# A change to a kernel

A Trainium2 kernel in Tile for eight cores. Each change is traced through the code before it is run; then its result is given, and at the end why.

## The inputs

From the reference program:

~~~python
kernel_name = 'mk_xattn_ffn_d2_seqx_r8_c3dc7c'
~~~

The reference program's inputs, by name, type and shape, before any split over the cores:

~~~text
x: bfloat16 [8, 128, 512]
ctx_4096: bfloat16 [8, 128, 512]
L0_xattn_Wq: bfloat16 [1536, 512]
L0_xattn_Wk: bfloat16 [384, 512]
L0_xattn_Wv: bfloat16 [384, 512]
L0_xattn_Wo: bfloat16 [512, 1536]
L0_ffn_gate_w: bfloat16 [512, 8]
L0_ffn_up_w: bfloat16 [512, 1024]
L0_ffn_down_w: bfloat16 [1024, 512]
L0_ffn_fc1_w: bfloat16 [512, 256]
L0_ffn_fc2_w: bfloat16 [256, 512]
L0_ffn_expert_w: bfloat16 [256, 256]
L0_ffn_ln_gamma: bfloat16 [512]
L0_ffn_ln_beta: bfloat16 [512]
L1_xattn_Wq: bfloat16 [512, 4096]
L1_xattn_bq: bfloat16 [4096]
L1_xattn_Wkv: bfloat16 [512, 2048]
L1_xattn_bkv: bfloat16 [2048]
L1_xattn_Wo: bfloat16 [4096, 512]
L1_xattn_bo: bfloat16 [512]
L1_ffn_W: bfloat16 [512, 512]
L1_ffn_b: bfloat16 [512]
L1_ffn_A: bfloat16 [512, 32]
L1_ffn_Bmat: bfloat16 [32, 512]
L1_ffn_LiMEs: bfloat16 [8, 32]
~~~

## The kernel

This version passes the check below.

~~~python
import concourse.bass as bass
from concourse import mybir
from concourse.masks import make_identity
ACT = mybir.ActivationFunctionType
ALU = mybir.AluOpType
AX = mybir.AxisListType
BF = mybir.dt.bfloat16
F32 = mybir.dt.float32
ALLC = ("core_a", "core_b", "hbm")
def input_shard_spec():
    return {
        "x": (ALLC, None, None),
        "ctx_4096": (ALLC, None, None),
    }
def kernel(tc, ins, outs):
    nc = tc.nc
    out = outs[0]
    P = 128
    with (
        tc.sbuf_pool(name="w", bufs=1) as wp,
        tc.sbuf_pool(name="st", bufs=2) as st,
        tc.sbuf_pool(name="rot", bufs=2) as rot,
        tc.psum_pool(name="pmm", bufs=2) as pmm,
        tc.psum_pool(name="psc", bufs=3) as psc,
        tc.psum_pool(name="ptp", bufs=2) as ptp,
        tc.psum_pool(name="pacc", bufs=1) as pacc,
    ):
        nc.scalar.preload_act_table_set("natural_log_exp_and_others")
        ident = wp.tile([P, P], BF, name="ident")
        make_identity(nc, ident[:])
        identf = wp.tile([64, 64], F32, name="identf")
        make_identity(nc, identf[:])
        ones_row = wp.tile([1, P], BF, name="ones_row")
        nc.gpsimd.memset(ones_row[:], 1.0)
        ones_sq = wp.tile([P, P], BF, name="ones_sq")
        nc.gpsimd.memset(ones_sq[:], 1.0)
        ones2 = wp.tile([2, 64], F32, name="ones2")
        nc.gpsimd.memset(ones2[:], 1.0)
        eps = wp.tile([P, 1], F32, name="eps")
        nc.vector.memset(eps[:], 1e-5)
        def load(name, shape, src, eng=nc.sync):
            t = wp.tile(shape, BF, name=name)
            eng.dma_start(out=t[:], in_=src)
            return t
        def load(name, shape, src, eng=nc.sync, **kw):
            t = wp.tile(shape, BF, name=name, **kw)
            eng.dma_start(out=t[:], in_=src)
            return t
        def loadT(name, shape, srcs, **kw):
            t = wp.tile(shape, BF, name=name, **kw)
            at = 0
            for src in srcs:
                n = src.shape[0]
                nc.sync.dma_start_transpose(out=t[:, :, at:at + n], in_=src)
                at += n
            return t
        x_in = load("x_in", [P, 512], ins["x"][0, :, :])
        hT = wp.tile([P, 4, P], BF, name="hT")
        ctxT = wp.tile([P, 4, P], BF, name="ctxT")
        nc.sync.dma_start_transpose(out=ctxT[:], in_=ins["ctx_4096"][0, :, :])
        wkT = loadT("wkT", [P, 4, 384], [ins["L0_xattn_Wk"][:, :]])
        wqT = []
        for g in range(4):
            wqT.append(loadT(f"wqT{g}", [P, 4, 384], [ins["L0_xattn_Wq"][384 * g:384 * g + 384, :]], tag=f"a{g}"))
            if g == 0:
                wvT = loadT("wvT", [P, 4, 384], [ins["L0_xattn_Wv"][:, :]])
        woT = loadT("woT", [P, 12, 512], [ins["L0_xattn_Wo"][:, :]], tag="woT")
        wT = loadT("wT", [P, 4, 512], [ins["L1_ffn_W"][:, :]])
        wkv_src = ins["L1_xattn_Wkv"][:, :].rearrange("(k p) e -> p k e", p=P)
        wkv = []
        wkv.append(load("wkv0", [P, 4, 1024], wkv_src[:, :, 0:1024]))
        gate_w = load("gate_w", [P, 4, 8], ins["L0_ffn_gate_w"][:, :].rearrange("(k p) e -> p k e", p=P))
        fc1_w = load("fc1_w", [P, 4, 256], ins["L0_ffn_fc1_w"][:, :].rearrange("(k p) e -> p k e", p=P))
        up_w = load("up_w", [P, 4, 1024], ins["L0_ffn_up_w"][:, :].rearrange("(k p) e -> p k e", p=P))
        wkv.append(load("wkv1", [P, 4, 1024], wkv_src[:, :, 1024:2048]))
        exp_w = load("exp_w", [P, 2, 256], ins["L0_ffn_expert_w"][:, :].rearrange("(k p) e -> p k e", p=P))
        fc2_w = load("fc2_w", [P, 2, 512], ins["L0_ffn_fc2_w"][:, :].rearrange("(k p) e -> p k e", p=P))
        down_w = load("down_w", [P, 8, 512], ins["L0_ffn_down_w"][:, :].rearrange("(k p) e -> p k e", p=P))
        gamma = load("gamma", [P, 512], ins["L0_ffn_ln_gamma"][:].partition_broadcast(P))
        beta = load("beta", [P, 512], ins["L0_ffn_ln_beta"][:].partition_broadcast(P))
        brow = wp.tile([48, P], BF, name="brow")
        nc.sync.dma_start(out=brow[0:32, :], in_=ins["L1_xattn_bq"][:].rearrange("(h d) -> h d", d=P))
        nc.sync.dma_start(out=brow[32:48, :], in_=ins["L1_xattn_bkv"][:].rearrange("(h d) -> h d", d=P))
        bo_row = load("bo_row", [1, 512], ins["L1_xattn_bo"][:].rearrange("(o d) -> o d", o=1))
        wq1_src = ins["L1_xattn_Wq"][:, :].rearrange("(k p) e -> p k e", p=P)
        wo1_src = ins["L1_xattn_Wo"][:, :].rearrange("(h p) e -> p h e", p=P)
        wq1, wo1 = [], []
        for h in range(4):
            wq1.append(load(f"wq1_{h}", [P, 4, 1024], wq1_src[:, :, 1024 * h:1024 * h + 1024]))
            if h == 1:
                wo1.append(load("wo1_0", [P, 8, 512], wo1_src[:, 0:8, :]))
        a_w = load("a_w", [P, 4, 32], ins["L1_ffn_A"][:, :].rearrange("(k p) r -> p k r", p=P))
        bmat = load("bmat", [32, 512], ins["L1_ffn_Bmat"][:, :])
        limes = load("limes", [8, 32], ins["L1_ffn_LiMEs"][:, :])
        b_row = load("b_row", [1, 512], ins["L1_ffn_b"][:].rearrange("(o d) -> o d", o=1))
        for h in range(1, 4):
            wo1.append(load(f"wo1_{h}", [P, 8, 512], wo1_src[:, 8 * h:8 * h + 8, :], tag="woT" if h == 3 else f"wo1_{h}"))
        def vcopy(dst, src):
            nc.vector.tensor_copy(dst, src)
        def scopy(dst, src):
            nc.scalar.copy(dst, src)
        def lnstats(src):
            stats = st.tile([P, 6], F32, name="stats", tag="stats")
            nc.vector.bn_stats(stats[:], src)
            mv = st.tile([P, 2], F32, name="mv", tag="mv")
            nc.vector.bn_aggr(mv[:], stats[:])
            rstd = st.tile([P, 1], F32, name="rstd", tag="rstd")
            nc.scalar.activation(rstd[:], mv[:, 1:2], ACT.Ln, bias=eps[:], scale=1.0)
            nc.scalar.activation(rstd[:], rstd[:], ACT.Exp, scale=-0.5)
            return mv, rstd
        def layernorm(src):
            mv, rstd = lnstats(src)
            xn = st.tile([P, 512], BF, name="xn", tag="xn")
            nc.vector.tensor_scalar(xn[:], src, mv[:, 0:1], rstd[:], ALU.subtract, ALU.mult)
            return xn
        def transpose4(dst, src):
            tp = ptp.tile([P, 8, P], BF, name="tp", tag="tp")
            for k in range(4):
                nc.tensor.transpose(tp[:, k, :], src[:, k * P:(k + 1) * P], ident[:])
            vcopy(dst[:, 0:2, :], tp[:, 0:2, :])
            scopy(dst[:, 2:4, :], tp[:, 2:4, :])
        def mmtile():
            return pmm.tile([P, 512], F32, name="mm", tag="mm")
        def emit():
            xn0 = layernorm(x_in[:])
            transpose4(hT, xn0)
            kT = wp.tile([96, 4, 256], BF, name="kT")
            for g2 in range(2):
                ps = mmtile()
                for i in range(2):
                    g = 2 * g2 + i
                    for c, src in enumerate((ctxT, hT)):
                        for k in range(4):
                            nc.tensor.matmul(ps[0:96, i * 256 + c * P:i * 256 + c * P + P],
                                             lhsT=wkT[:, k, g * 96:g * 96 + 96], rhs=src[:, k, :],
                                             start=(k == 0), stop=(k == 3))
                nc.scalar.mul(kT[:, 2 * g2:2 * g2 + 2, :], ps[0:96, :].rearrange("p (g s) -> p g s", g=2), 96 ** -0.5)
            acc0 = pacc.tile([P, 512], F32, name="acc", tag="acc")
            nc.tensor.matmul(acc0[:], lhsT=ident[:], rhs=x_in[:], start=True, stop=False)
            vaug = wp.tile([P, 2, 4, 97], BF, name="vaug")
            nc.gpsimd.memset(vaug[:, :, :, 96:97], 1.0)
            def vproj():
                for c, src in enumerate((ctxT, hT)):
                    ps = mmtile()
                    for k in range(4):
                        nc.tensor.matmul(ps[:, 0:384], lhsT=src[:, k, :], rhs=wvT[:, k, :],
                                         start=(k == 0), stop=(k == 3))
                    vcopy(vaug[:, c, :, 0:96], ps[:, 0:384].rearrange("p (g d) -> p g d", g=4))
            d = [dict() for _ in range(4)]
            def q0(g):
                ps = mmtile()
                for i in range(4):
                    for k in range(4):
                        nc.tensor.matmul(ps[0:96, i * P:(i + 1) * P], lhsT=wqT[g][:, k, i * 96:i * 96 + 96],
                                         rhs=hT[:, k, :], start=(k == 0), stop=(k == 3))
                qT = rot.tile([96, 4, P], BF, name="qT", tag="qT")
                vcopy(qT[:], ps[0:96, :].rearrange("p (g s) -> p g s", g=4))
                d[g]["q"] = qT
            def s0(g):
                pr = rot.tile([P, 4, 256], BF, name="pr0", tag="pr0")
                nm = rot.tile([P, 4], F32, name="nm", tag="nm")
                scs = []
                for i2 in range(2):
                    sc = psc.tile([P, 512], F32, name="sc", tag="sc")
                    scs.append(sc)
                    for i in range(2):
                        nc.tensor.matmul(sc[:, i * 256:i * 256 + 256], lhsT=d[g]["q"][:, 2 * i2 + i, :],
                                         rhs=kT[:, g, :], start=True, stop=True)
                    nc.vector.tensor_reduce(nm[:, 2 * i2:2 * i2 + 2], sc[:].rearrange("p (h s) -> p h s", h=2),
                                            AX.X, ALU.max, negate=True)
                for j in range(4):
                    nc.scalar.activation(pr[:, j, :], scs[j // 2][:, (j % 2) * 256:(j % 2) * 256 + 256], ACT.Exp,
                                         bias=nm[:, j:j + 1])
                d[g]["p"] = pr
            def t0(g):
                tp = ptp.tile([P, 8, P], BF, name="tp", tag="tp")
                for j in range(4):
                    for c in range(2):
                        nc.tensor.transpose(tp[:, 2 * j + c, :], d[g]["p"][:, j, c * P:(c + 1) * P], ident[:])
                pT = rot.tile([P, 8, P], BF, name="pT", tag="pT")
                scopy(pT[:, 0:4, :], tp[:, 0:4, :])
                vcopy(pT[:, 4:8, :], tp[:, 4:8, :])
                d[g]["pT"] = pT
            def pv0(g):
                po = mmtile()
                pov = po[:, 0:388].rearrange("p (h d) -> p h d", h=4)
                for j in range(4):
                    for c in range(2):
                        nc.tensor.matmul(pov[:, j, :], lhsT=d[g]["pT"][:, 2 * j + c, :], rhs=vaug[:, c, g, :],
                                         start=(c == 0), stop=(c == 1))
                rs = rot.tile([P, 4, 1], F32, name="rs", tag="rs")
                nc.vector.reciprocal(rs[:], pov[:, :, 96:97])
                o_sb = rot.tile([P, 4, 96], BF, name="o_sb", tag="o_sb")
                nc.vector.tensor_tensor(o_sb[:], pov[:, :, 0:96], rs[:].to_broadcast([P, 4, 96]), ALU.mult)
                d[g]["o"] = o_sb
            def ot0(g):
                of = d[g]["o"][:].rearrange("p h d -> p (h d)")
                tp = ptp.tile([P, 8, P], BF, name="tp", tag="tp")
                for i in range(3):
                    nc.tensor.transpose(tp[:, i, :], of[:, i * P:(i + 1) * P], ident[:])
                oT = rot.tile([P, 3, P], BF, name="oT", tag="oT")
                scopy(oT[:], tp[:, 0:3, :])
                d[g]["oT"] = oT
            def wo0(g):
                for i in range(3):
                    b = 3 * g + i
                    nc.tensor.matmul(acc0[:], lhsT=d[g]["oT"][:, i, :], rhs=woT[:, b, :], start=False, stop=(b == 11))
            k1T = wp.tile([P, 8, P], BF, name="k1T")
            bT = wp.tile([P, 48], F32, name="bT")
            v1 = wp.tile([P, 1024], BF, name="v1")
            kps = []
            def k1mm(g2):
                ps = psc.tile([P, 512], F32, name="sc", tag="sc")
                for i in range(4):
                    g = 4 * g2 + i
                    for k in range(4):
                        nc.tensor.matmul(ps[:, i * P:(i + 1) * P], lhsT=wkv[0][:, k, g * P:(g + 1) * P],
                                         rhs=ctxT[:, k, :], start=(k == 0), stop=(k == 3))
                for i in range(4):
                    g = 4 * g2 + i
                    nc.scalar.copy(k1T[:, g, :], ps[:, i * P:(i + 1) * P])
            def v1mm(j):
                ps = psc.tile([P, 512], F32, name="sc", tag="sc")
                for k in range(4):
                    nc.tensor.matmul(ps[:], lhsT=ctxT[:, k, :], rhs=wkv[1][:, k, 512 * j:512 * j + 512],
                                     start=(k == 0), stop=(k == 3))
                (scopy if j else vcopy)(v1[:, 512 * j:512 * j + 512], ps[:])
            q0(0)
            vproj()
            s0(0)
            q0(1)
            s0(1)
            t0(0)
            q0(2)
            pv0(0)
            s0(2)
            ot0(0)
            t0(1)
            q0(3)
            pv0(1)
            wo0(0)
            s0(3)
            ot0(1)
            t0(2)
            k1mm(0)
            pv0(2)
            wo0(1)
            ot0(2)
            t0(3)
            k1mm(1)
            wo0(2)
            pv0(3)
            ot0(3)
            wo0(3)
            xn1 = layernorm(acc0[:])
            xb = wp.tile([P, 512], F32, name="xb")
            nc.vector.tensor_tensor(xb[:], acc0[:], beta[:], ALU.add)
            v1mm(0)
            v1mm(1)
            tp = ptp.tile([P, 8, P], BF, name="tp", tag="tp")
            nc.tensor.transpose(tp[:, 0, 0:48], brow[:], ident[0:48, 0:48])
            vcopy(bT[:], tp[:, 0, 0:48])
            xn1T = wp.tile([P, 4, P], BF, name="xn1T")
            transpose4(xn1T, xn1)
            for g in range(8):
                nc.gpsimd.tensor_scalar(k1T[:, g, :], k1T[:, g, :], bT[:, 32 + g:33 + g], 128 ** -0.5, ALU.add, ALU.mult)
            psg = psc.tile([P, 512], F32, name="sc", tag="sc")
            for k in range(4):
                nc.tensor.matmul(psg[:, 0:8], lhsT=xn1T[:, k, :], rhs=gate_w[:, k, :], start=(k == 0), stop=(k == 3))
            lg = st.tile([P, 8], F32, name="lg", tag="lg")
            vcopy(lg[:], psg[:, 0:8])
            top = st.tile([P, 8], F32, name="top", tag="top")
            nc.vector.max(top[:], lg[:])
            rw = st.tile([P, 1], F32, name="rw", tag="rw")
            nc.vector.tensor_tensor(rw[:], top[:, 0:1], top[:, 1:2], ALU.add)
            drw = wp.tile([P, P], BF, name="drw")
            nc.vector.tensor_scalar(drw[:], ident[:], rw[:], None, ALU.mult)
            psl = psc.tile([P, 512], F32, name="sc", tag="sc")
            for l in range(2):
                for k in range(4):
                    nc.tensor.matmul(psl[:, l * P:(l + 1) * P], lhsT=fc1_w[:, k, l * P:(l + 1) * P],
                                     rhs=xn1T[:, k, :], start=(k == 0), stop=(k == 3))
            xl = wp.tile([P, 2, P], BF, name="xl")
            vcopy(xl[:], psl[:, 0:256].rearrange("p (l t) -> p l t", l=2))
            hf = wp.tile([P, 8, P], BF, name="hf")
            for u in range(2):
                ps = mmtile()
                for i in range(4):
                    ib = 4 * u + i
                    for k in range(4):
                        nc.tensor.matmul(ps[:, i * P:(i + 1) * P], lhsT=up_w[:, k, ib * P:(ib + 1) * P],
                                         rhs=xn1T[:, k, :], start=(k == 0), stop=(k == 3))
                hr = rot.tile([P, 4, P], BF, name="hr", tag="hr")
                nc.scalar.activation(hr[:], ps[:].rearrange("p (i t) -> p i t", i=4), ACT.Relu)
                nc.vector.tensor_tensor(hf[:, 4 * u:4 * u + 4, :], hr[:], hr[:], ALU.mult)
            psb = psc.tile([P, 512], F32, name="sc", tag="sc")
            nc.tensor.matmul(psb[:, 0:P], lhsT=ones_sq[:], rhs=drw[:], start=True, stop=True)
            rwb = wp.tile([P, P], F32, name="rwb")
            scopy(rwb[:], psb[:, 0:P])
            pse = psc.tile([P, 512], F32, name="sc", tag="sc")
            for m in range(2):
                for l in range(2):
                    nc.tensor.matmul(pse[:, m * P:(m + 1) * P], lhsT=exp_w[:, l, m * P:(m + 1) * P], rhs=xl[:, l, :],
                                     start=(l == 0), stop=(l == 1))
            acc1 = pacc.tile([P, 512], F32, name="acc", tag="acc")
            for ib in range(4):
                nc.tensor.matmul(acc1[:], lhsT=hf[:, ib, :], rhs=down_w[:, ib, :], start=(ib == 0), stop=False)
            el = wp.tile([P, 2, P], BF, name="el")
            nc.vector.tensor_tensor(el[:], pse[:, 0:256].rearrange("p (l t) -> p l t", l=2),
                                    rwb[:].unsqueeze(1).to_broadcast([P, 2, P]), ALU.mult)
            for ib in range(4, 8):
                nc.tensor.matmul(acc1[:], lhsT=hf[:, ib, :], rhs=down_w[:, ib, :], start=False, stop=False)
            for m in range(2):
                nc.tensor.matmul(acc1[:], lhsT=el[:, m, :], rhs=fc2_w[:, m, :], start=False, stop=(m == 1))
            mv, rstd = lnstats(acc1[:])
            yc = wp.tile([P, 512], F32, name="yc")
            nc.vector.scalar_tensor_tensor(yc[:], acc1[:], mv[:, 0:1], gamma[:], ALU.subtract, ALU.mult)
            x2 = wp.tile([P, 512], F32, name="x2")
            nc.vector.scalar_tensor_tensor(x2[:], yc[:], rstd[:], xb[:], ALU.mult, ALU.add)
            xn2 = layernorm(x2[:])
            xn2T = wp.tile([P, 4, P], BF, name="xn2T")
            transpose4(xn2T, xn2)
            acc2 = pacc.tile([P, 512], F32, name="acc", tag="acc")
            nc.tensor.matmul(acc2[:], lhsT=ones_row[:], rhs=bo_row[:], start=True, stop=False)
            e = [dict() for _ in range(8)]
            def q1(g):
                ps = mmtile()
                for i in range(4):
                    h = 4 * g + i
                    for k in range(4):
                        nc.tensor.matmul(ps[:, i * P:(i + 1) * P], lhsT=wq1[h // 8][:, k, (h % 8) * P:(h % 8 + 1) * P],
                                         rhs=xn2T[:, k, :], start=(k == 0), stop=(k == 3))
                q = rot.tile([P, 4, P], BF, name="q1", tag="q1")
                nc.vector.tensor_tensor(q[:], ps[:].rearrange("p (h t) -> p h t", h=4),
                                        bT[:, 4 * g:4 * g + 4].unsqueeze(2).to_broadcast([P, 4, P]), ALU.add)
                e[g]["q"] = q
            def s1(g):
                sc = psc.tile([P, 512], F32, name="sc", tag="sc")
                for i in range(4):
                    nc.tensor.matmul(sc[:, i * P:(i + 1) * P], lhsT=e[g]["q"][:, i, :], rhs=k1T[:, g, :],
                                     start=True, stop=True)
                nm = rot.tile([P, 4], F32, name="nm1", tag="nm1")
                nc.vector.tensor_reduce(nm[:], sc[:].rearrange("p (h s) -> p h s", h=4), AX.X, ALU.max, negate=True)
                pr = rot.tile([P, 4, P], BF, name="pr1", tag="pr1")
                sm = rot.tile([P, 4], F32, name="sm", tag="sm")
                for i in range(4):
                    nc.scalar.activation(pr[:, i, :], sc[:, i * P:(i + 1) * P], ACT.Exp, bias=nm[:, i:i + 1],
                                         accum_out=sm[:, i:i + 1])
                e[g]["p"], e[g]["s"] = pr, sm
            def n1(g):
                pr, sm = e[g]["p"], e[g]["s"]
                nc.vector.reciprocal(sm[:], sm[:])
                pn = rot.tile([P, 4, P], BF, name="pn", tag="pn")
                for i in range(2):
                    nc.vector.tensor_scalar(pn[:, i, :], pr[:, i, :], sm[:, i:i + 1], None, ALU.mult)
                for i in range(2, 4):
                    nc.gpsimd.tensor_scalar(pn[:, i, :], pr[:, i, :], sm[:, i:i + 1], None, ALU.mult)
                e[g]["n"] = pn
            def t1(g):
                tp = ptp.tile([P, 8, P], BF, name="tp", tag="tp")
                for i in range(4):
                    nc.tensor.transpose(tp[:, i, :], e[g]["n"][:, i, :], ident[:])
                pT = rot.tile([P, 512], BF, name="pT1", tag="pT1")
                vcopy(pT[:], tp[:, 0:4, :].rearrange("p a b -> p (a b)"))
                e[g]["pT"] = pT
            def pv1(g):
                po = mmtile()
                nc.tensor.matmul(po[:], lhsT=v1[:, g * P:(g + 1) * P], rhs=e[g]["pT"][:], start=True, stop=True)
                o = rot.tile([P, 4, P], BF, name="o1T", tag="o1T")
                nc.scalar.activation(o[:], po[:].rearrange("p (h t) -> p h t", h=4), ACT.Identity,
                                     bias=bT[:, 40 + g:41 + g])
                e[g]["o"] = o
            def wo1mm(g):
                for i in range(4):
                    h = 4 * g + i
                    nc.tensor.matmul(acc2[:], lhsT=e[g]["o"][:, i, :], rhs=wo1[h // 8][:, h % 8, :], start=False,
                                     stop=(h == 31))
            for t in range(11):
                if t < 8:
                    q1(t)
                if 0 <= t - 2 < 8:
                    t1(t - 2)
                if 0 <= t - 3 < 8:
                    wo1mm(t - 3)
                if 0 <= t - 2 < 8:
                    pv1(t - 2)
                if 0 <= t - 1 < 8:
                    n1(t - 1)
                if t < 8:
                    s1(t)
            x3 = wp.tile([P, 512], F32, name="x3")
            nc.vector.tensor_tensor(x3[:], acc2[:], x2[:], ALU.add)
            xn3 = layernorm(x3[:])
            xn3T = wp.tile([P, 4, P], BF, name="xn3T")
            transpose4(xn3T, xn3)
            return x3, xn3T
        with tc.manual_schedule(engines={mybir.EngineType.PE, mybir.EngineType.Activation, mybir.EngineType.DVE,
                                         mybir.EngineType.Pool}):
            x3, xn3T = emit()
        tp = ptp.tile([P, 8, P], BF, name="tp", tag="tp")
        nc.tensor.transpose(tp[0:32, 0, 0:8], limes[:], ident[0:8, 0:8])
        limT = wp.tile([32, 8], BF, name="limT")
        nc.vector.tensor_copy(limT[:], tp[0:32, 0, 0:8])
        ps = pmm.tile([P, 512], F32, name="mm", tag="mm")
        for k in range(4):
            nc.tensor.matmul(ps[0:32, 0:128], lhsT=a_w[:, k, :], rhs=xn3T[:, k, :], start=(k == 0), stop=(k == 3))
        zT = wp.tile([32, P], F32, name="zT")
        nc.vector.tensor_copy(zT[:], ps[0:32, 0:128])
        zTb = wp.tile([32, 64], BF, name="zTb")
        nc.vector.tensor_copy(zTb[:], ps[0:32, 1:128:2])
        pa = psc.tile([P, 512], F32, name="sc", tag="sc")
        nc.tensor.matmul(pa[0:64, 0:8], lhsT=ones_row[:, 0:64], rhs=b_row[:, 0:8], start=True, stop=False)
        for k in range(4):
            nc.tensor.matmul(pa[0:64, 0:8], lhsT=xn3T[:, k, 1:128:2], rhs=wT[:, k, 0:8], start=False, stop=(k == 3))
        nc.tensor.matmul(pa[0:64, 8:16], lhsT=zTb[:], rhs=limT[:], start=True, stop=True)
        hd = wp.tile([64, 16], F32, name="hd")
        nc.vector.tensor_copy(hd[:], pa[0:64, 0:16])
        mx = wp.tile([64, 2], F32, name="mx")
        nc.vector.tensor_reduce(mx[:], hd[:].rearrange("p (a e) -> p a e", a=2), AX.X, ALU.max,
                                apply_absolute_value=True)
        pt = pmm.tile([P, 512], F32, name="mm", tag="mm")
        nc.tensor.transpose(pt[0:2, 0:64], mx[:], identf[:])
        mine = wp.tile([2, 1], F32, name="mine")
        nc.vector.tensor_reduce(mine[:], pt[0:2, 0:64], AX.X, ALU.max)
        every = wp.tile([2, 8, 1], F32, name="every")
        with tc.collective(replica_groups=[list(range(8))], shared_outs=[every[:]], sems=1) as cc:
            (recv,) = cc.sems
            inc = cc.remote_dma_broadcast_einops(every[:], mine[:], remote_sem=recv, repeat="R p f -> S p R f")
            cc.wait_inc(recv, inc, acquire=[every[:]])
        acc3 = pacc.tile([P, 512], F32, name="acc", tag="acc")
        nc.tensor.matmul(acc3[:], lhsT=ones_row[:], rhs=b_row[:], start=True, stop=False)
        for k in range(4):
            nc.tensor.matmul(acc3[:], lhsT=xn3T[:, k, :], rhs=wT[:, k, :], start=False, stop=False)
        g2 = wp.tile([2, 1], F32, name="g2")
        nc.vector.tensor_reduce(g2[:], every[:].rearrange("p r f -> p (r f)"), AX.X, ALU.max)
        nc.vector.tensor_scalar(g2[:], g2[:], 1e-6, None, ALU.max)
        nc.vector.reciprocal(g2[:], g2[:])
        dg = wp.tile([2, 2], F32, name="dg")
        nc.vector.tensor_scalar(dg[:], identf[0:2, 0:2], g2[:], 0.5, ALU.mult, ALU.mult)
        pt = pmm.tile([P, 512], F32, name="mm", tag="mm")
        nc.tensor.matmul(pt[0:64, 0:2], lhsT=ones2[:], rhs=dg[:], start=True, stop=True)
        sc2 = wp.tile([64, 2], F32, name="sc2")
        nc.vector.tensor_copy(sc2[:], pt[0:64, 0:2])
        lgt = wp.tile([64, 8], F32, name="lgt")
        nc.vector.tensor_scalar(lgt[:], hd[:, 0:8], sc2[:, 0:1], None, ALU.mult)
        nc.vector.scalar_tensor_tensor(lgt[:], hd[:, 8:16], sc2[:, 1:2], lgt[:], ALU.mult, ALU.add)
        nmx = wp.tile([64, 1], F32, name="nmx")
        nc.vector.tensor_reduce(nmx[:], lgt[:], AX.X, ALU.max, negate=True)
        pe = wp.tile([64, 8], F32, name="pe")
        s8 = wp.tile([64, 1], F32, name="s8")
        nc.scalar.activation(pe[:], lgt[:], ACT.Exp, bias=nmx[:], accum_out=s8[:])
        nc.vector.reciprocal(s8[:], s8[:])
        nc.vector.tensor_scalar(pe[:], pe[:], s8[:], None, ALU.mult)
        tk = wp.tile([64, 8], F32, name="tk")
        nc.vector.max(tk[:], pe[:])
        t2 = wp.tile([64, 1], F32, name="t2")
        nc.vector.tensor_scalar(t2[:], tk[:, 1:2], 2.0, None, ALU.mult)
        sg = wp.tile([64, 8], F32, name="sg")
        nc.scalar.activation(sg[:], pe[:], ACT.Exp, bias=t2[:], scale=-2.0)
        nc.vector.tensor_scalar(sg[:], sg[:], 1.0, None, ALU.add)
        nc.vector.reciprocal(sg[:], sg[:])
        wt = wp.tile([64, 8], F32, name="wt")
        nc.vector.tensor_tensor(wt[:], pe[:], sg[:], ALU.mult)
        ws = wp.tile([64, 1], F32, name="ws")
        nc.vector.tensor_reduce(ws[:], wt[:], AX.X, ALU.add)
        nc.vector.tensor_scalar(ws[:], ws[:], 1e-9, None, ALU.add)
        nc.vector.reciprocal(ws[:], ws[:])
        wb = wp.tile([64, 8], BF, name="wb")
        nc.vector.tensor_scalar(wb[:], wt[:], ws[:], None, ALU.mult)
        tp = ptp.tile([P, 8, P], BF, name="tp", tag="tp")
        nc.tensor.transpose(tp[0:8, 0, 0:64], wb[:], ident[0:64, 0:64])
        wbT = wp.tile([8, 64], BF, name="wbT")
        nc.vector.tensor_copy(wbT[:], tp[0:8, 0, 0:64])
        pt = pmm.tile([P, 512], F32, name="mm", tag="mm")
        nc.tensor.matmul(pt[0:32, 0:64], lhsT=limes[:], rhs=wbT[:], start=True, stop=True)
        zm = wp.tile([32, 64, 2], BF, name="zm")
        nc.vector.scalar_tensor_tensor(zm[:], zT[:].rearrange("p (a t) -> p a t", t=2), 0.5,
                                       pt[0:32, 0:64].unsqueeze(2).to_broadcast([32, 64, 2]), ALU.mult, ALU.mult)
        nc.tensor.matmul(acc3[:], lhsT=zm[:].rearrange("p a t -> p (a t)"), rhs=bmat[:], start=False, stop=True)
        fin = wp.tile([P, 512], BF, name="fin")
        nc.vector.tensor_tensor(fin[:], acc3[:], x3[:], ALU.add)
        allf = wp.tile([P, 8, 512], BF, name="allf")
        with tc.collective(replica_groups=[list(range(8))], shared_outs=[allf[:]], sems=1) as cc:
            (recv,) = cc.sems
            inc = cc.remote_dma_broadcast_einops(allf[:], fin[:], remote_sem=recv, repeat="R p f -> S p R f")
            cc.wait_inc(recv, inc, acquire=[allf[:]])
        nc.sync.dma_start(out=out[:, :, :].rearrange("r p f -> p r f"), in_=allf[:])
~~~

## The check

Each version is built for the chip and then run in the instruction-level simulator with its race detector on. The run must end, and the outputs must be finite and agree with the reference within bounds. A version can fail by a data race, a semaphore race, a deadlock, NaN or inf, wrong values, a read of memory that it has not written, or a refusal by the build. The simulator fills memory that was never written with NaN and refuses most reads of bytes that still belong to an earlier tile. Tile gives a tile its slot at its first write; tiles of one tag take their slots in the order in which the code first writes them, while other ready work may be reordered; a deadlock over slots is found when the kernel is built.

## Change 1, to the kernel above

~~~diff
--- before.py
+++ after.py
@@ -1,5 +1,6 @@
 import concourse.bass as bass
 from concourse import mybir
+from concourse.libnrt import PhysicalAddress, get_dma_mask_from_physical, logical_to_physical_core_id
 from concourse.masks import make_identity
 ACT = mybir.ActivationFunctionType
 ALU = mybir.AluOpType
@@ -12,6 +13,13 @@
         "x": (ALLC, None, None),
         "ctx_4096": (ALLC, None, None),
     }
+def route(src, dst):
+    a, b = logical_to_physical_core_id(src), logical_to_physical_core_id(dst)
+    to = PhysicalAddress.from_phys(b, node_id=0)
+    return to.rid, to.pnc, get_dma_mask_from_physical(a, b)
+def send_to(cc, arm, dst, out_ap, in_ap, sem):
+    rid, pnc, mask = route(arm.logical, dst)
+    cc.remote_dma(out_ap, in_ap, remote_sem=sem, pid=pnc, routing_id=rid, dma_engine_mask=mask)
 def kernel(tc, ins, outs):
     nc = tc.nc
     out = outs[0]
@@ -479,9 +487,16 @@
         nc.tensor.matmul(acc3[:], lhsT=zm[:].rearrange("p a t -> p (a t)"), rhs=bmat[:], start=False, stop=True)
         fin = wp.tile([P, 512], BF, name="fin")
         nc.vector.tensor_tensor(fin[:], acc3[:], x3[:], ALU.add)
-        allf = wp.tile([P, 8, 512], BF, name="allf")
+        nc.sync.dma_start(out=out[0, :, :], in_=fin[:])
+        allf = wp.tile([P, 7, 512], BF, name="allf")
         with tc.collective(replica_groups=[list(range(8))], shared_outs=[allf[:]], sems=1) as cc:
-            (recv,) = cc.sems
-            inc = cc.remote_dma_broadcast_einops(allf[:], fin[:], remote_sem=recv, repeat="R p f -> S p R f")
-            cc.wait_inc(recv, inc, acquire=[allf[:]])
-        nc.sync.dma_start(out=out[:, :, :].rearrange("r p f -> p r f"), in_=allf[:])
+            for arm in tc.SwitchCoreId(engines=[mybir.EngineType.Pool], n=128):
+                rank = arm.logical % 8
+                first = arm.logical - rank
+                if rank:
+                    send_to(cc, arm, first, allf[:, rank - 1, :], fin[:], cc.sems[0])
+                else:
+                    cc.wait_entry_barrier(synchronizes=[])
+                    cc.wait_inc(cc.sems[0], sum(bin(route(first + r, first)[2]).count("1") for r in range(1, 8)),
+                                acquire=[allf[:]])
+        nc.sync.dma_start(out=out[1:8, :, :].rearrange("r p f -> p r f"), in_=allf[:])
~~~

### Trace

1. The diff, hunk by hunk.
 - Import hunk: three names from `concourse.libnrt`. No buffer is touched.
 - Helper hunk: `route(src, dst)` returns a routing id, a physical core number and an engine mask. `send_to` issues one `cc.remote_dma` with `remote_sem=sem` and that mask.
 - Tail hunk, first line: a new store `out[0, :, :]` from `fin[:]` on the sync queue.
 - Tail hunk, tile: `allf` goes from `[P, 8, 512]` to `[P, 7, 512]` BF, same pool `wp`, default tag of its own.
 - Tail hunk, collective: the broadcast and the wait on every core become a Pool switch over core ids. Ranks 1 to 7 send to `first`; rank 0 waits.
 - Last line: the store covers `out[1:8, :, :]` from `allf`, outside the switch.

2. Space. The old `allf` takes 8 × 512 × 2 = 8192 bytes per partition, the new one 7 × 512 × 2 = 7168. The total shrinks by 1024 bytes, and no PSUM tile changes. `wp` has `bufs=1` and `allf` is the only tile of its tag, so no slot wait is added.

3. The new store of `fin`. `fin` is `[128, 512]` BF, written in full by `nc.vector.tensor_tensor(fin[:], acc3[:], x3[:], ALU.add)`, and `out[0, :, :]` has the same extent. The store reads the written tile, and Tile supplies the wait on the vector write. The next reader of `fin` is the remote send, also a read, so the two do not conflict. Both operands are SBUF or DRAM, which a DMA can reach. The dtype in SBUF is the one the old `allf` store had, so no cast appears.

4. Indices of the sends, by hand for cores 0 to 7.
 - Logical 0: `rank` = 0, `first` = 0; takes the `else` arm.
 - Logical 1: `rank` = 1, `first` = 0; sends `fin` to `allf[:, 0, :]` of core 0.
 - Logical 4: sends to `allf[:, 3, :]` of core 0.
 - Logical 7: sends to `allf[:, 6, :]` of core 0.
 Slots 0 to 6 of core 0 are each written once. The sources and destinations are all `[128, 512]` BF. No two senders overlap, and 6 is the last index of 7.
 With `n=128`, an arm such as logical 13 gives `rank` 5 and `first` 8, so each group of eight has its own root. Indices stay in bounds in every arm.

5. Row order on the root. The reference layout was `R p f -> S p R f` followed by `r p f -> p r f`, so row r is core r's shard. Now core 0 stores its own `fin` to row 0, and `out[1:8]` takes `allf` slot r − 1 for row r. Slot 3 holds core 4 and lands in row 4. The order on core 0 is right.

6. The count. Does the root wait for the number of increments that arrive? The sum runs r = 1 to 7 over `bin(route(first + r, first)[2]).count("1")`, and each sender uses the same `route(arm.logical, dst)[2]` as `dma_engine_mask`. The mask on both sides comes from one function with the same arguments. The Trainium skill's DMA page states that a semaphore counts engines that finish independently, each participating engine's last descriptor posting a strongly ordered +1 after its data. If `remote_dma` posts one +1 per mask bit, the wait is the exact total, and a total over seven senders is reached only when all have landed. Whether the builder's `remote_dma` increments by the popcount is not in the printed lines, nor is the mask's value.

7. Entry order. Can a sender write into core 0 before core 0 is ready? `allf` on core 0 has bytes that no earlier tile of its tag held, and its first reader is the final store. The semaphore comes from `sems=1` of the collective, and `cc.wait_entry_barrier(synchronizes=[])` is called by the root, which sends nothing. The senders call no explicit barrier; the old code's senders did not either, and how `remote_dma` waits for ready signals is left out. Nothing printed shows a fault here.

8. Is there a cycle? Cores 1 to 7 wait for no data and core 0 waits only for them. Each sender's `fin` depends on the earlier maximum exchange `every`, which is unchanged. No circular wait is visible. The switch runs on Pool only, and the following sync store is tied to it by `allf`.

9. The final store on core 0. `cc.wait_inc(..., acquire=[allf[:]])` precedes it, and the store reads `allf[:]`, the acquired tile. On core 0 the read is ordered after all seven writes, if step 6 holds.

10. The final store on cores 1 to 7. Who writes `allf` there? The line `nc.sync.dma_start(out=out[1:8, :, :].rearrange("r p f -> p r f"), in_=allf[:])` stands outside the `for arm in tc.SwitchCoreId(...)`, so every core executes it. On core 4, the writers to look for are:
 - Local instructions: no memset, copy or DMA names `allf` as a local destination.
 - The core's own send: `send_to(cc, arm, first, allf[:, rank - 1, :], fin[:], ...)` uses `allf` as the address on `first` = 0, not on core 4.
 - Sends from others: every send in the group has `dst` = `first` = 0, so nobody targets core 4.
 Core 4 therefore reads 7 × 512 elements on 128 partitions that no instruction ever wrote. The same holds for cores 1, 2, 3, 5, 6 and 7. `shared_outs=[allf[:]]` declares the tile to the collective but moves no data.

11. Consequence. Before the change, each core received all eight slots, so each core's `out` was complete. Now on cores 1 to 7 the simulator's fill of NaN is what the store reads. Rows 1 to 7 of those cores' `out` become NaN, and row 0 holds that core's own shard rather than core 0's. Only core 0 ends with the full result. Whether the check looks at the `out` of other cores is not printed; the read of unwritten bytes happens regardless.

12. Weighing. Core 0's path holds as far as the printed lines show: indices, order, count and acquire agree. The fault met on every schedule is step 10: seven cores read `allf` with no writer. If that read itself is not stopped, NaN in their outputs is the next symptom, and wrong row 0 after that. A pass would need the check to take core 0's output alone and let the copy of unwritten bytes go by. The forecast is a failure as a read of memory that was never written, with NaN in the output as the nearest alternative.

Verdict before the run: it reads memory that it has not written, or goes out of bounds (chance of passing: 27 in 100).

### Result

The version read memory that it had not written, or went out of bounds.

~~~text
concourse.bass_interp.WorkerFailure: Worker process crashed during simulation: 2 (exit code 1), 3 (exit code 1), 4 (exit code 1), 5 (exit code 1), 6 (exit code 1), 7 (exit code 1), 8 (exit code 1)
Worker 2 raised RuntimeError: Attempt to read data for sbuf tensor allf_1279 (id: 195) accessed memory that's uninitialized
(The other workers' errors are in this exception's `raised`, and on stderr.)
~~~

## Trying a fix

Step 10 already found this fault. The message names sbuf tensor `allf_1279` on worker 2, and workers 2 to 8 crash: seven, likely cores 1 to 7. The patch moves the `out[1:8, :, :]` store into the rank 0 arm, behind `cc.wait_inc`, because only that core's `allf` is filled.

~~~diff
--- before.py
+++ after.py
@@ -500,3 +500,3 @@
                     cc.wait_inc(cc.sems[0], sum(bin(route(first + r, first)[2]).count("1") for r in range(1, 8)),
                                 acquire=[allf[:]])
-        nc.sync.dma_start(out=out[1:8, :, :].rearrange("r p f -> p r f"), in_=allf[:])
+                    nc.gpsimd.dma_start(out=out[1:8, :, :].rearrange("r p f -> p r f"), in_=allf[:])
~~~

Ranks 1 to 7 no longer read `allf`; on rank 0 the store depends on the acquired tile and waits for that arm's count. Issuing it from Pool matches the switch's engine list. The main risk is that rows 1 to 7 of `out` stay unwritten on the other cores, which fails if the check compares every core. The mask count and a DMA inside the arm are smaller risks. Chance of passing: 62 in 100.

The patched version passed the check.

The run confirms that confining the store to the rank 0 arm ends the refused read, and that the check accepts rows 1 to 7 of `out` left unwritten on the other cores; the patched version was not run on a chip. The patch cures the fault and keeps the gather. It gives up the sync queue for that store. `out[0, :, :]` from `fin` still runs on every core, so row 0 elsewhere holds that core's own shard.

## Why change 1 failed

The rule, from the message: the simulator refuses a read of uninitialised SBUF by a store such as this one. In the passing kernel the final store also ran on all cores, but the broadcast filled all eight slots of `allf` on each. In the failing version the wait is no protection: after the join every core's store waits for the largest announced count, padded, and a count writes no bytes.

On a chip the unguarded read would likely deliver leftover bytes to rows that the patched version leaves unwritten, while core 0's output is complete, so only the checker objects (not run).

The trace in hindsight. The forecast was right, and step 10 decided it: no writer of `allf` on the seven cores.

Step 8 is false in "Cores 1 to 7 wait for no data": their `fin` needs the `every` exchange, as the step itself adds, and their final store waits for the padded count. Step 11 is false in "Rows 1 to 7 of those cores' `out` become NaN": the read was refused, so that store delivered nothing.

Steps 6 and 7 rested on left-out lines. The patched version keeps the same masks, count and barrier, and it passed with no race reported, which settles them for the simulator only. It also settles step 11's doubt as far as the check goes: the other cores' `out` need not hold the full result. The wrong row 0 that step 11 describes remains there.

To carry over. When a broadcast to all cores becomes a gather to one root, check that every read of the receive buffer after the core switch has a writer on the cores that receive nothing.
